# A change to a kernel

A Trainium2 kernel in raw Bass. Each change is traced through the code before it is run; then its result is given, and at the end why.

## The inputs

The reference program's inputs, by name, type and shape:

~~~text
x: float32 [8, 256, 256]
ctx_1024: float32 [8, 256, 256]
g_xattn: float32 [1]
g_ffn: float32 [1]
L0_xattn_Wq: float32 [256, 256]
L0_xattn_Wk: float32 [256, 256]
L0_xattn_Wv: float32 [256, 256]
L0_ffn_clip_x: float32 [1]
L0_ffn_clip_down: float32 [1]
L0_ffn_w_gate: float32 [704, 256]
L0_ffn_w_up: float32 [704, 256]
L0_ffn_w_down: float32 [256, 704]
~~~

## The kernel

This version passes the check below. Parts that the changes do not touch are left out, as marked.

~~~python
from contextlib import ExitStack
import concourse.bass as bass
from concourse import mybir
P = 128
F32 = mybir.dt.float32
BF16 = mybir.dt.bfloat16
I16 = mybir.dt.int16
ALU = mybir.AluOpType
ACT = mybir.ActivationFunctionType
AX = mybir.AxisListType
B, S, D, I = 8, 256, 256, 704
KT = D // P
QT = S // P
NT = B * QT
HALF = B * S // 2
CH = 512
FULL = I // P
REST = I - FULL * P
# ... lines 19 to 25 stand in the diff
MASKED = -1e30
SCORE_SCALE = float(D) ** -0.5
# ... lines 28 to 35 stand in the diff
    assert S == 256 and D == 256 and REST == P // 2 and B == 8 and HALF == 2 * CH
    with ExitStack() as stack:
        def sb(name, shape, dt=F32):
            return stack.enter_context(nc.sbuf_tensor(name, shape, dt))
        def sem(name):
            return stack.enter_context(nc.semaphore(name))
        xs = sb("xs", [P, NT, D])
        shared = sb("shared", [P, (2 * FULL + 1) * HALF])
        XC = B * 2 * KT * S
        xc = shared[:, 0:XC].rearrange("p (b n t s) -> p b n t s", b=B, n=2, t=KT)
        wgu = shared[:, XC:XC + SLOTS * 2 * D].rearrange("p (s n d) -> p s n d", s=SLOTS, n=2)
        hid = shared[:].rearrange("p (s n) -> p s n", n=HALF)
# ... lines 48 to 51 left out
        wd = sb("wd", [P, KT, SLOTS * P])
        scalars = sb("scalars", [P, 4])
        tanh_g = sb("tanh_g", [P, 2])
# ... lines 55 to 58 left out
        ident = sb("ident", [P, P])
        ident_bf = sb("ident_bf", [P, P], BF16)
        causal = sb("causal", [P, S])
# ... lines 62 to 76 left out
        r_bc = [sb(f"r_bc{p}", [P, S]) for p in range(2)]
        uT = [sb(f"uT{p}", [P, KT, S]) for p in range(2)]
# ... lines 79 to 81 left out
        neg_scores = [sb(f"neg_scores{p}", [P, S + P]) for p in range(2)]
        probs0 = [sb(f"probs0_{p}", [P, S]) for p in range(2)]
        probs1 = [sb(f"probs1_{p}", [P, P]) for p in range(2)]
        vh = [sb(f"vh{p}", [P, QT, D]) for p in range(2)]
        xn2 = sb("xn2", [P, NT, D])
# ... lines 87 to 92 left out
        wmax = sb("wmax", [P, SLOTS, 2])
        wscale = sb("wscale", [P, SLOTS, 2])
        winv = sb("winv", [P, SLOTS, 2])
        wgu_i16 = sb("wgu_i16", [P, 2, 2, D], I16)
        wgu_q = sb("wgu_q", [P, SLOTS, 2, D], BF16)
        wdmax = sb("wdmax", [P, KT])
        wdscale = sb("wdscale", [P, KT])
        wdinv = sb("wdinv", [P, KT])
# ... lines 101 to 109 stand in the diff
        act_inv = sb("act_inv", [P, 2])
        gu_scale = sb("gu_scale", [P, SLOTS, 2])
        ints = sb("ints", [P, HQ_BUFS * (2 * FULL + 1) * P], I16)
        xq_i16 = sb("xq_i16", [P, KT, B * S], I16)
        xq = sb("xq", [P, KT, B * S], BF16)
        silu0 = sb("silu0", [P, HALF])
# ... lines 116 to 122 stand in the diff
        ps = stack.enter_context(nc.psum_tensor("ps", [P, 8, CH], F32))
        U, V0, V1, SC, AT, X2, RB, WT = range(8)
        VB = (V0, V1, WT, V0, V1, WT, V0, V1)
        TB = (U, V0, V1, SC, X2, WT, AT, RB)
        TURN_ORDER = (5, 0, 1, 2, 4, 3, 6, 7)
        def bank(n):
            return ps[:, n, :]
        def bank2(n):
            return ps[:, n, :].rearrange("p (t d) -> p t d", t=2)
        def inverse2(b):
            return rstd2[:, b] if b < LAST - 1 else xfactor[:, B - 2 + QT * (b - B + 2):B - 2 + QT * (b - B + 3)]
        def xn2_rows(b):
            return xn2[:, QT * b:QT * (b + 1), :]
        def turned(b):
            return TURN_ORDER.index(b) + 1
        def ctxT(b):
            return xc[:, b, 0]
        def xT(b):
# ... lines 141 to 152 stand in the diff
        wv_g_ready = sem("wv_g_ready")
        scalars_here = sem("scalars_here")
        c_here = [sem(f"c_here{b}") for b in range(2)]
        xT0_here = [sem(f"xT0_here{e}") for e in range(KT)]
        xT1_here = sem("xT1_here")
        xc_here = [sem(f"xc_here{b}") for b in range(2, B)]
        x_here = [sem(f"x_here{n}") for n in range(5)]
# ... lines 160 to 166 stand in the diff
        tanh_done = sem("tanh_done")
        exp_clip_done = sem("exp_clip_done")
        clip_step = sem("clip_step")
# ... lines 170 to 179 left out
        rbc_ready = sem("rbc_ready")
# ... lines 181 to 208 left out
        wdscale_done = sem("wdscale_done")
        wdinv_done = sem("wdinv_done")
        wdint_done = sem("wdint_done")
        wd_q_done = sem("wd_q_done")
        wgu_tr = sem("wgu_tr")
        wguT_ready = sem("wguT_ready")
# ... lines 215 to 222 stand in the diff
        act_scale_done = sem("act_scale_done")
        act_inv_done = sem("act_inv_done")
        gu_scale_done = sem("gu_scale_done")
# ... lines 226 to 232 left out
        silu_done = [sem(f"silu_done{h}") for h in range(2)]
        up_out_done = sem("up_out_done")
        hid_done = [sem(f"hid_done{h}") for h in range(2)]
        hmax_done = sem("hmax_done")
        out_scale_done = sem("out_scale_done")
        hq_int_act = sem("hq_int_act")
# ... lines 239 to 247 stand in the diff
        def x_group(b):
            return 0 if b == 0 else 1 if b == 1 else 1 + b // 2
        block = stack.enter_context(nc.Block())
        @block.sync
        def _(sp):
            def load_x(n):
                b0, b1 = X_GROUPS[n]
                sp.dma_start(xs[:, QT * b0:QT * b1, :], x[:, QT * b0:QT * b1, :]).then_inc(x_here[n], 16)
            def load_xc(b):
                sp.dma_start(xc[:, b], xc_in[b]).then_inc(xc_here[b - 2], 16)
            def load_wgu(n):
                sp.dma_start(wgu[:, 2 * n:2 * n + 2], wgu_in[:, 2 * n:2 * n + 2]).then_inc(wgu_here[n], 16)
            sp.dma_start(wq_sb[:, 0], wq_in[:, 0]).then_inc(wq_here[0], 16)
            sp.dma_start(wk_sb[:], wk_in).then_inc(wk_here, 16)
            sp.dma_start(ctxT(0), xc_in[0, :, 0]).then_inc(c_here[0], 16)
            sp.dma_start(xT(0)[:, 0], xc_in[0, :, 1, 0]).then_inc(xT0_here[0], 16)
            sp.dma_start(xT(1), xc_in[1, :, 1]).then_inc(xT1_here, 16)
            sp.dma_start(ctxT(1), xc_in[1, :, 0]).then_inc(c_here[1], 16)
            sp.wait_ge(wv_here, 16)
# ... lines 267 to 273 left out
            sp.dma_start(wd[:], wd_in).then_inc(wd_here, 16)
            load_xc(5)
            load_wgu(2)
            load_x(4)
            load_xc(6)
# ... lines 279 to 288 stand in the diff
            nc.gpsimd.memset(dense[:], 1.0).then_inc(dense_set, 1)
            nc.gpsimd.memset(ones[:], 1.0).then_inc(ones_set, 1)
            nc.gpsimd.memset(ident[:], 0.0).then_inc(zeroed, 1)
# ... lines 292 to 294 left out
            nc.gpsimd.affine_select(out=ident[:], in_=ident[:], compare_op=ALU.not_equal, fill=1.0, base=0,
                                    pattern=[[-1, P]], channel_multiplier=1).then_inc(consts, 1)
            nc.gpsimd.affine_select(out=causal[:, 0:P], in_=causal[:, 0:P], compare_op=ALU.is_ge, fill=MASKED, base=0,
# ... lines 298 to 304 stand in the diff
                nc.gpsimd.tensor_scalar(var1[:, b], mv1[:, b, :, 1], LN_EPS, 1.0, ALU.add, ALU.mult).then_inc(
                    var1_done, 1)
                pool.wait_ge(var1_done, b + 1)
                nc.gpsimd.tensor_tensor(rstd1[:, b], var1[:, b], minus_half[:], ALU.pow).then_inc(rstd1_done, 1)
            def inverse_deviation2(b):
                pool.wait_ge(mv2_done, b + 1 if b < LAST else B + 1)
                nc.gpsimd.tensor_scalar(var2[:, b], mv2[:, b, :, 1], LN_EPS, 1.0, ALU.add, ALU.mult).then_inc(
# ... lines 312 to 316 left out
            def apply2(b):
                nc.gpsimd.tensor_scalar(neg_mean[:, b], mv2[:, b, :, 0], -1.0, 1.0, ALU.mult, ALU.mult).then_inc(
# ... lines 319 to 321 left out
                for t in range(QT):
                    last = nc.gpsimd.tensor_scalar(xn2[:, QT * b + t, :], xs[:, QT * b + t, :], neg_mean[:, b, t:t + 1],
                                                   rstd2[:, b, t:t + 1], ALU.add, ALU.mult)
# ... lines 325 to 327 left out
            pool.wait_ge(tanh_done, 1)
            pool.wait_ge(wv_here, 16)
            nc.gpsimd.tensor_scalar(wvT_g[:].rearrange("p k d -> p (k d)"), wvT[:].rearrange("p k d -> p (k d)"),
                                    tanh_g[:, 0:1], 1.0, ALU.mult, ALU.mult).then_inc(wv_g_ready, 1)
# ... lines 332 to 342 left out
            for b in (LAST - 1, LAST):
                pool.wait_ge(rstd2_done, b + 1)
                pool.wait_ge(neg_dev_done, QT * (b - LAST + 2))
                for t in range(QT):
                    last = nc.gpsimd.tensor_scalar(xn2[:, QT * b + t, :], neg_dev[:, QT * (b - LAST + 1) + t, :],
                                                   inverse2(b)[:, t:t + 1], -1.0, ALU.mult, ALU.mult)
# ... lines 349 to 351 left out
            nc.gpsimd.tensor_scalar(xq_i16[:, :, 2 * CH:3 * CH], xn2T[:], act_inv[:, 0:1], 1.0, ALU.mult,
                                    ALU.mult).then_inc(xq_int_pool, 1)
            pool.wait_ge(act_scale_done, 1)
            nc.gpsimd.tensor_scalar(gu_scale[:].rearrange("p s n -> p (s n)"), wscale[:].rearrange("p s n -> p (s n)"),
                                    act_scale[:, 0:1], 1.0, ALU.mult, ALU.mult).then_inc(gu_scale_done, 1)
            for i in range(FULL):
                pool.wait_ge(silu_done[1], i + 1)
# ... lines 359 to 379 stand in the diff
                for _ in range(products):
                    nc.tensor.matmul(bank(bk), dense[:].to_broadcast([P, P]), dense[:].to_broadcast([P, CH]), start=True,
                                     stop=True)
            def keep_warm(products, bk):
                for _ in range(products):
                    nc.tensor.matmul(bank(bk)[:, 0:P], ones[:], ones[:], start=True, stop=True)
            def values_tile(b, k):
                weights = wvT_g if b == LAST else wvT
                for e in range(KT):
                    last = nc.tensor.matmul(bank2(VB[b])[:, k, :], ctxT(b)[:, e, k * P:(k + 1) * P], weights[:, e, :],
# ... lines 390 to 411 left out
            def spread_deviation(b):
                pe.wait_ge(rstd1_done, b + 1)
                if b >= 1:
                    pe.wait_ge(rbc_ready, b)
                for t in range(QT):
# ... lines 417 to 428 stand in the diff
                    for f in range(KT):
                        last = nc.tensor.matmul(bank(SC)[:, c0:c0 + n], ctxT(b)[:, f, k * P:(k + 1) * P],
                                                uT[b % 2][:, f, k * P:S], start=(f == 0), stop=(f == KT - 1))
                last.then_inc(scores_done, 1)
            def attend(b):
# ... lines 434 to 438 left out
                nc.tensor.matmul(bank2(AT)[:, 0, :], probs0[p][:, 0:P], vh[p][:, 0, :], start=True, stop=True)
                nc.tensor.matmul(bank2(AT)[:, 1, :], probs0[p][:, P:S], vh[p][:, 0, :], start=True, stop=False)
                nc.tensor.matmul(bank2(AT)[:, 1, :], probs1[p][:], vh[p][:, 1, :], start=False,
                                 stop=True).then_inc(attn_done, 1)
            def transposes2(b):
                pe.wait_ge(xn2_ready, b + 1)
                for e in range(KT):
                    for t in range(QT):
                        last = nc.tensor.transpose(bank2(TB[b])[:, e, t * P:(t + 1) * P],
                                                   xn2[:, QT * b + t, e * P:(e + 1) * P], ident[:])
                last.then_inc(tr2_done, 1)
            def turn_gate_up(n, bk):
                pe.wait_ge(wgu_q_done, 2 * n + 2)
                view = ps[:, bk, :].bitcast(BF16).rearrange("p (s n k i) -> p s n k i", s=2, n=2, k=KT)
# ... lines 453 to 458 left out
            def turn_down(n, bk):
                pe.wait_ge(wd_q_done, 1)
                view = ps[:, bk, :].bitcast(BF16)[:, 0:3 * D].rearrange("p (s h) -> p s h", s=3)
# ... lines 462 to 465 left out
                last.then_inc(wd_tr, 1)
            def spread_max(n, bk):
                pe.wait_ge(clip_diag_done, 2)
                pe.wait_ge(col_max_done, n + 1)
                nc.tensor.matmul(bank(bk)[:, 0:P], col_max[:, n:n + 1].to_broadcast([P, P]), clip_diag[:, n, :],
# ... lines 471 to 474 left out
            for h in range(KT):
                pe.wait_ge(wq_c_ready, h + 1)
                for e, bk in enumerate((X2, AT)):
                    last = nc.tensor.matmul(bank(bk)[:, 0:D], wq_c[:, h, e * P:(e + 1) * P], wk_sb[:, h, :],
# ... lines 479 to 505 left out
                attend(b)
            p = LAST % 2
            pe.wait_ge(vh_ready, LAST - 1)
# ... lines 509 to 516 stand in the diff
            scores(LAST)
# ... lines 518 to 524 stand in the diff
            pe.wait_ge(exp_done, B)
            pe.wait_ge(vh_ready, B)
            nc.tensor.matmul(bank(RB)[:, 0:D], probs0[p][:, 0:P], vh[p][:, 0, :], start=False, stop=True).then_inc(
                attn_done, 1)
            nc.tensor.matmul(bank(SC)[:, 0:D], probs0[p][:, P:S], vh[p][:, 0, :], start=False, stop=False)
            pe.wait_ge(exp_done, B + 1)
            pe.wait_ge(vh_ready, B + 1)
            nc.tensor.matmul(bank(SC)[:, 0:D], probs1[p][:], vh[p][:, 1, :], start=False, stop=True).then_inc(
# ... lines 533 to 538 left out
            keep_warm(WARM_BEFORE_MAX, AT)
            pe.wait_ge(x1_out, 1)
            spread_max(0, RB)
# ... lines 542 to 544 left out
            pe.wait_ge(act_scale_done, 1)
# ... lines 546 to 548 left out
            def gate_banks_read(half):
                return silu_done[half]
            def up_banks_read(half):
                return hid_done[0] if half == 0 else up_out_done
# ... lines 553 to 557 left out
            def hidden(i, half):
                for g, (read, done) in enumerate(((gate_banks_read(half), gate_done[half]),
# ... lines 560 to 562 left out
                    for c in range(2):
                        for k in range(KT):
# ... lines 565 to 567 left out
                            last = nc.tensor.matmul(bank(4 * half + 2 * g + c), wguT[:, i, g, k, :],
                                                    xq[:, k, col:col + CH], start=(k == 0), stop=(k == KT - 1))
                    last.then_inc(done, 1)
            for i in range(FULL):
# ... lines 572 to 575 left out
            pe.wait_ge(silu_done[0], FULL)
            pe.wait_ge(hid_done[0], FULL)
            for c in range(2):
                for g, done in enumerate((gate_done[0], up_done[0])):
                    for half in range(2):
                        rows = slice(half * REST, (half + 1) * REST)
                        for k in range(KT):
                            col = (2 * half + c) * CH
                            last = nc.tensor.matmul(ps[rows, 2 * g + c, :], wguT[:, FULL, g, k, rows],
                                                    xq[:, k, col:col + CH], start=(k == 0), stop=(k == KT - 1))
                    last.then_inc(done, 1)
# ... lines 587 to 615 stand in the diff
            act.dma_start(xs[:, 0:QT, :], x[:, 0:QT, :]).then_inc(x_here[0], 16)
            act.dma_start(wvT[:], wvT_in).then_inc(wv_here, 16)
            act.dma_start(xT(0)[:, 1], xc_in[0, :, 1, 1]).then_inc(xT0_here[1], 16)
            act.dma_start(xs[:, QT:2 * QT, :], x[:, QT:2 * QT, :]).then_inc(x_here[1], 16)
            act.dma_start(scalars[:], scalars_in).then_inc(scalars_here, 16)
            def deviation_out(b):
                act.wait_ge(rb_done, b + 1)
                nc.scalar.copy(r_bc[b % 2][:], bank(RB)[:, 0:S]).then_inc(rbc_ready, 1)
            def exponentials(b):
                p = b % 2
                act.wait_ge(max_done, b + 1)
                first = nc.scalar.activation(probs0[p][:], neg_scores[p][:, 0:S], ACT.Exp, bias=neg_max[:, b, 0:1], scale=-1.0,
                                     accum_out=row_sum[:, b, 0:1])
                if b == LAST:
                    first.then_inc(exp_done, 1)
                    act.wait_ge(max_done, b + 2)
                nc.scalar.activation(probs1[p][:], neg_scores[p][:, S:S + P], ACT.Exp, bias=neg_max[:, b, 1:2],
                                     scale=-1.0, accum_out=row_sum[:, b, 1:2]).then_inc(exp_done, 1)
            def values_out(b):
                act.wait_ge(v_done, b + 1)
                act.wait_ge(inv_sum_done, b + 1)
                for k in range(QT):
                    if b == LAST and k == 1:
                        act.wait_ge(inv_sum_done, b + 2)
                    last = nc.scalar.activation(vh[b % 2][:, k, :], bank2(VB[b])[:, k, :], ACT.Copy,
                                                scale=inv_sum[:, b, k:k + 1])
# ... lines 642 to 644 left out
            def quantise_weights(s):
                p = s % 2
                act.wait_ge(winv_done, s // 2 + 1)
                for g in range(2):
                    last = nc.scalar.activation(wgu_i16[:, p, g, :], wgu[:, s, g, :], ACT.Copy,
                                                scale=winv[:, s, g:g + 1])
                last.then_inc(wint_done, 1)
                act.wait_ge(wint_done, s + 1)
                nc.scalar.copy(wgu_q[:, s].rearrange("p n d -> p (n d)"),
                               wgu_i16[:, p].rearrange("p n d -> p (n d)")).then_inc(wgu_q_done, 1)
            def quantise_down_weights(t):
                act.wait_ge(wdinv_done, 1)
                nc.scalar.activation(wd_i16[:, t, :], wd[:, t, :], ACT.Copy, scale=wdinv[:, t:t + 1]).then_inc(
                    wdint_done, 1)
            def wguT_out(n, bk):
                act.wait_ge(wgu_tr, n + 1)
# ... lines 661 to 677 stand in the diff
            deviation_out(0)
            deviation_out(1)
            act.wait_ge(scalars_here, 16)
            nc.scalar.activation(tanh_g[:], scalars[:, 0:2], ACT.Tanh).then_inc(tanh_done, 1)
            nc.scalar.activation(exp_clip[:], scalars[:, 2:4], ACT.Exp, scale=-1.0).then_inc(exp_clip_done, 1)
# ... lines 683 to 693 left out
                    quantise_weights(2)
                if b == 5:
                    quantise_down_weights(1)
# ... lines 697 to 706 stand in the diff
            nc.scalar.activation(silu0[:, 0:1], scalars[:, 0:1], ACT.Silu).then_inc(silu_loaded, 1)
            act.wait_ge(mv2_done, LAST)
            for t in range(QT):
                nc.scalar.activation(neg_dev[:, t, :], xs[:, NT - 2 * QT + t, :], ACT.Identity,
                                     bias=mv2[:, LAST - 1, t, 0:1], scale=-1.0).then_inc(neg_dev_done, 1)
            for t, bk in enumerate((RB, SC)):
                act.wait_ge(mv2_done, LAST + t + 1)
                nc.scalar.activation(neg_dev[:, QT + t, :], bank(bk)[:, 0:D], ACT.Identity, bias=mv2[:, LAST, t, 0:1],
                                     scale=-1.0).then_inc(neg_dev_done, 1)
            for t, bk in enumerate((RB, SC)):
                nc.scalar.copy(xs[:, NT - QT + t, :], bank(bk)[:, 0:D]).then_inc(x1_out, 1)
            for n, b in enumerate((4, 5)):
                act.wait_ge(tr2_done, turned(b))
                nc.scalar.copy(xn2T[:, :, n * S:(n + 1) * S], bank2(TB[b])).then_inc(xn2T_ready, 1)
            act.wait_ge(act_inv_done, 1)
            for b in (1, 3, 6, 7):
                act.wait_ge(tr2_done, turned(b))
                nc.scalar.activation(xq_i16[:, :, b * S:(b + 1) * S], bank2(TB[b]), ACT.Copy,
                                     scale=act_inv[:, 0:1]).then_inc(xq_int_act, 1)
            def silu_unit(i, half, p):
                act.wait_ge(gate_done[half], i + 1)
                if half == 0 and i > 0:
                    act.wait_ge(hid_done[0], i)
                if half == 1 and i > 1:
                    act.wait_ge(hid_done[1], i - 1)
                dst = silu0 if half == 0 else silu1[p]
                nc.scalar.activation(dst[:], ps[:, 4 * half:4 * half + 2, :].rearrange("p c n -> p (c n)"),
                                     ACT.Silu, scale=gu_scale[:, i, 0:1]).then_inc(silu_done[half], 1)
            def up_out(i, p):
                act.wait_ge(up_done[1], i + 1)
                nc.scalar.activation(up_sb[p][:], ps[:, 6:8, :].rearrange("p c n -> p (c n)"), ACT.Copy,
                                     scale=gu_scale[:, i, 1:2]).then_inc(up_out_done, 1)
            act.wait_ge(gu_scale_done, 1)
            act.wait_ge(silu_loaded, 1)
            for i in range(FULL):
# ... lines 742 to 744 left out
            act.wait_ge(hid_done[0], FULL)
            for c in range(2):
                act.wait_ge(gate_done[0], FULL + c + 1)
# ... lines 748 to 769 stand in the diff
                dve.wait_ge(x_here[x_group(b)], 16)
                for t in range(QT):
                    last = nc.vector.bn_stats(bn1[:, b, t, :], xs[:, QT * b + t, :])
# ... lines 773 to 778 left out
            def scale_queries(b, f):
                dve.wait_ge(u_done, KT * b + f + 1)
                dve.wait_ge(rbc_ready, b + 1)
                nc.vector.tensor_tensor(uT[b % 2][:, f, :], query_bank(b, f), r_bc[b % 2][:],
                                        ALU.mult).then_inc(uT_ready, 1)
            def scale_queries_whole(b):
                dve.wait_ge(u_done, KT * (b + 1))
                dve.wait_ge(rbc_ready, b + 1)
                nc.vector.tensor_tensor(uT[b % 2][:], bank2(U), r_bc[b % 2][:].unsqueeze(1).to_broadcast([P, KT, S]),
                                        ALU.mult).then_inc(uT_ready, KT)
            def row_max(b):
                dve.wait_ge(scores_done, b + 1)
                for k, (c0, n) in enumerate(((0, S), (S, P))):
                    last = nc.vector.tensor_tensor_reduce(neg_scores[b % 2][:, c0:c0 + n], bank(SC)[:, c0:c0 + n],
                                                          causal[:, 0:n], -1.0, -MASKED, ALU.add, ALU.min,
# ... lines 794 to 800 left out
            def residual(b):
                dve.wait_ge(attn_done, b + 1)
                rows = xs[:, QT * b:QT * (b + 1), :].rearrange("p t d -> p (t d)")
                nc.vector.scalar_tensor_tensor(out=rows, in0=bank(AT), scalar=tanh_g[:, 0:1], in1=rows, op0=ALU.mult,
                                               op1=ALU.add).then_inc(x1_done, 1)
            def stats2(b):
                dve.wait_ge(x1_done, b + 1)
                for t in range(QT):
                    last = nc.vector.bn_stats(bn2[:, b, t, :], xs[:, QT * b + t, :])
# ... lines 810 to 824 left out
            def weight_scale(n):
                dve.wait_ge(wmax_done, n + 1)
                nc.vector.tensor_scalar(wscale[:, 2 * n:2 * n + 2], wmax[:, 2 * n:2 * n + 2], 1.0 / QMAX, None,
                                        ALU.mult).then_inc(wscale_done, 1)
# ... lines 829 to 843 left out
            def down_weight_scale():
                dve.wait_ge(wdmax_done, KT)
                nc.vector.tensor_scalar(wdscale[:], wdmax[:], 1.0 / QMAX, None, ALU.mult).then_inc(wdscale_done, KT)
                dve.wait_ge(wdscale_done, KT)
                nc.vector.reciprocal(wdinv[:], wdscale[:]).then_inc(wdinv_done, 1)
            def clip_scales():
                dve.wait_ge(exp_clip_done, 1)
                nc.vector.tensor_scalar(one_exp[:], exp_clip[:], 1.0, None, ALU.add).then_inc(clip_step, 1)
# ... lines 852 to 854 left out
                nc.vector.tensor_scalar(clip_scale[:], sig_clip[:], 1.0 / QMAX, None, ALU.mult).then_inc(clip_step, 1)
                dve.wait_ge(clip_step, 3)
                dve.wait_ge(consts, 2)
                for n in range(2):
                    nc.vector.tensor_scalar(clip_diag[:, n, :], ident[:], clip_scale[:, n:n + 1], None,
                                            ALU.mult).then_inc(clip_diag_done, 1)
# ... lines 861 to 866 left out
            for b in range(LAST):
                if b >= 1:
                    if b == 1:
                        dve.wait_ge(tanh_done, 1)
# ... lines 871 to 893 left out
                if b == LAST - 1:
                    dve.wait_ge(wgu_tr, 3)
                    nc.vector.tensor_copy(wguT[:, 4:6].rearrange("p s n k i -> p (s n k i)"),
                                          ps[:, X2, :].bitcast(BF16)).then_inc(wguT_last, 1)
# ... lines 898 to 907 left out
            for t, bk in enumerate((RB, SC)):
                dve.wait_ge(attn_done, B + t)
                nc.vector.bn_stats(bn2[:, LAST, t, :], bank(bk)[:, 0:D]).then_inc(bn2_done, 1)
# ... lines 911 to 918 left out
            nc.vector.tensor_tensor_reduce(xmax_all[:], xmax[:], xfactor[:], 1.0, 0.0, ALU.mult, ALU.max,
                                           accum_out=col_max[:, 0:1]).then_inc(col_max_done, 1)
            def global_scale(n, bk):
                dve.wait_ge(max_spread, n + 1)
                nc.vector.tensor_reduce(act_scale[:, n:n + 1], bank(bk)[:, 0:P], AX.X, ALU.max).then_inc(
                    act_scale_done, 1)
                dve.wait_ge(act_scale_done, n + 1)
                nc.vector.reciprocal(act_inv[:, n:n + 1], act_scale[:, n:n + 1]).then_inc(act_inv_done, 1)
            global_scale(0, RB)
            def input_ints(b):
                dve.wait_ge(tr2_done, turned(b))
                nc.vector.tensor_scalar(xq_i16[:, :, b * S:(b + 1) * S], bank2(TB[b]), act_inv[:, 0:1], None,
                                        ALU.mult).then_inc(xq_int_dve, 1)
            def input_clip(k, c):
                cols = (slice(None), k, slice(c * CH, (c + 1) * CH))
                nc.vector.tensor_scalar(xq[cols], xq_i16[cols], QMAX, -QMAX - 1, ALU.min, ALU.max).then_inc(
# ... lines 935 to 944 left out
            input_clip(slice(0, KT), 2)
            dve.wait_ge(xq_int_act, 4)
            input_clip(slice(0, KT), 3)
            def product(i):
                dve.wait_ge(up_done[0], i + 1)
                dve.wait_ge(silu_done[0], i + 1)
                nc.vector.scalar_tensor_tensor(
                    out=hid[:, 2 * i, :], in0=ps[:, 2:4, :].rearrange("p c n -> p (c n)"),
                    scalar=gu_scale[:, i, 1:2], in1=silu0[:], op0=ALU.mult, op1=ALU.mult).then_inc(hid_done[0], 1)
            def largest_hidden(n, first, count):
                nc.vector.tensor_reduce(hmax[:, n:n + 1],
                                        hid[:, first:first + count, :].rearrange("p s n -> p (s n)"), AX.X, ALU.max,
# ... lines 957 to 959 left out
            dve.wait_ge(hid_done[0], 1)
            largest_hidden(0, 0, 1)
            for i in range(1, FULL):
                product(i)
                dve.wait_ge(hid_done[1], i)
                dve.wait_ge(hid_done[0], i + 1)
                largest_hidden(i, 2 * i - 1, 2)
            for c in range(2):
                cols = slice(c * CH, (c + 1) * CH)
                dve.wait_ge(up_done[0], FULL + c + 1)
                dve.wait_ge(silu_done[0], FULL + c + 1)
                nc.vector.scalar_tensor_tensor(out=hid[:, 2 * FULL, cols], in0=bank(2 + c),
                                               scalar=gu_scale[:, FULL, 1:2], in1=silu0[:, cols], op0=ALU.mult,
                                               op1=ALU.mult).then_inc(hid_done[0], 1)
            dve.wait_ge(hid_done[1], FULL)
            dve.wait_ge(hid_done[0], FULL + 2)
            largest_hidden(FULL, 2 * FULL - 1, 2)
            dve.wait_ge(hmax_done, FULL + 1)
# ... lines 978 to 1016 stand in the diff
    from concourse.bass_utils import run_bass_kernel_spmd
    given = {name: np.ascontiguousarray(value) for name, value in inputs.items()}
    def turned(a):
        return a.transpose(0, 2, 1).reshape(B, KT, P, S).transpose(0, 2, 1, 3)
    def by_rows(a):
        return a.reshape(KT, P, D).transpose(1, 0, 2)
    def slots(a):
        rest = a[FULL * P:I]
        return np.concatenate([a[0:FULL * P], rest, rest]).reshape(SLOTS, P, D).transpose(1, 0, 2)
    down = given["L0_ffn_w_down"].reshape(KT, P, I).transpose(1, 0, 2)
    scalars = np.concatenate([given[name].reshape(1) for name in
                              ("g_xattn", "g_ffn", "L0_ffn_clip_x", "L0_ffn_clip_down")])
    arrays = {
        "x": given["x"].reshape(NT, P, D).transpose(1, 0, 2),
        "xc": np.stack([turned(given["ctx_1024"]), turned(given["x"])], axis=2),
# ... lines 1032 to 1034 left out
        "scalars": np.broadcast_to(scalars, (P, 4)),
        "wgu": np.stack([slots(given["L0_ffn_w_gate"]), slots(given["L0_ffn_w_up"])], axis=2),
        "wd": np.concatenate([down, down[:, :, FULL * P:I]], axis=2),
    }
    arrays = {f"in_{name}": np.ascontiguousarray(a) for name, a in arrays.items()}
    nc = bacc.Bacc("TRN2", target_bir_lowering=False, num_devices=1)
    args = [nc.dram_tensor(name, a.shape, mybir.dt.from_np(a.dtype), kind="ExternalInput").ap()
            for name, a in arrays.items()]
    out = nc.dram_tensor("out_0", (P, STEPS, 2, D), F32, kind="ExternalOutput").ap()
# ... lines 1044 to 1047 stand in the diff
~~~

## The check

Each version is built for the chip and then run in the instruction-level simulator with its race detector on. The run must end, and the outputs must be finite and agree with the reference within bounds. A version can fail by a data race, a semaphore race, a deadlock, NaN or inf, wrong values, a read of memory that it has not written, or a refusal by the build. The simulator fills memory that was never written with NaN and refuses most reads of bytes that still belong to an earlier tile. The race detector takes semaphore waits and drains, with what follows from them, as order. Queue order serves between TensorE's matmuls and transposes, except in the row-tile case below; on another engine it does not order a compute instruction's write after an earlier compute instruction's read, whatever the distance. It also counts as data races, when nothing orders them, two engines on one PSUM bank and 32-partition quadrant, reads included; two matmuls from different row tiles of one tiling mode into one bank and quadrant; and two Pool instructions in which different Q7 cores both read or both write the same 16 partitions, the cores being counted from each operand's start partition. A wait on an engine's compute instruction covers its earlier compute instructions. Most reads of SBUF or PSUM bytes last written under another tensor's name are refused, padding included.

## Change 1, to the kernel above

~~~diff
--- before.py
+++ after.py
@@ -19,7 +19,6 @@
 SLOTS = FULL + 1
 STEPS = NT // 2
 LAST = B - 1
-OUT_PAIRS = 3
 HQ_BUFS = 3
 QMAX = 127.0
 LN_EPS = 1e-5
@@ -28,8 +27,7 @@
 WARM_AT_START = 10
 WARM_BEFORE_MAX = 2
 WARM_AT_BARRIER2 = 7
-WARM_BEFORE_MAX2 = 15
-FIRST_ACT_SLOTS = 6
+FIRST_SLOTS = 6
 SECOND_ACT_SLOTS = 7
 THIRD_ACT_SLOTS = 7
 def gated_block(nc, x, xc_in, wq_in, wk_in, wvT_in, scalars_in, wgu_in, wd_in, out):
@@ -101,9 +99,7 @@
         wd_i16 = sb("wd_i16", [P, KT, SLOTS * P], I16)
         wd_q = sb("wd_q", [P, KT, SLOTS * P], BF16)
         wguT = sb("wguT", [P, SLOTS, 2, KT, P], BF16)
-        wdT = sb("wdT", [P, FULL, D], BF16)
-        wdT_rest = sb("wdT_rest", [P, 2, D], BF16)
-        wd_row = sb("wd_row", [P, D])
+        wdT = sb("wdT", [P, SLOTS, D], BF16)
         col_max = sb("col_max", [P, 2])
         clip_diag = sb("clip_diag", [P, 2, P])
         act_scale = sb("act_scale", [P, 2])
@@ -116,7 +112,7 @@
         silu1 = [sb(f"silu1_{p}", [P, HALF]) for p in range(2)]
         up_sb = [sb(f"up_sb{p}", [P, HALF]) for p in range(2)]
         hmax = sb("hmax", [P, FULL + 1])
-        out_scale = sb("out_scale", [P, 2, D])
+        out_scale = sb("out_scale", [P, KT])
         hq_i16 = [ints[:, p * (2 * FULL + 1) * P:(p + 1) * (2 * FULL + 1) * P].rearrange("p (s n) -> p s n", n=P)
                   for p in range(HQ_BUFS)]
         hq = [sb(f"hq{p}", [P, 2 * FULL + 1, P], BF16) for p in range(HQ_BUFS)]
@@ -141,12 +137,12 @@
             return xc[:, b, 1]
         def query_bank(b, f):
             return bank(SC)[:, 0:S] if b == 0 and f == 1 else bank2(U)[:, f, :]
-        def x1_pair(c):
-            return xs[:].rearrange("p (s c) d -> p s c d", s=2)[:, :, c, :]
-        def down_bank(c, half):
-            return ps[:, 2 * (c % OUT_PAIRS) + half, 0:D]
-        def down_pair(c):
-            return ps[:, 2 * (c % OUT_PAIRS):2 * (c % OUT_PAIRS) + 2, 0:D]
+        x1T = xn2[:].rearrange("p t d -> p (t d)").rearrange("p (c t n) -> p c t n", c=STEPS, t=KT)
+        X1T_BANKS = (6, 7, 0, 1, 2, 3, 4, 5)
+        def down_half(c, t):
+            if c in (0, STEPS - 1):
+                return ps[:, 6 + t, 0:2 * P]
+            return bank2(c - 1)[:, t, :]
         wq_here = [sem(f"wq_here{h}") for h in range(KT)]
         wk_here = sem("wk_here")
         wv_here = sem("wv_here")
@@ -160,7 +156,6 @@
         wgu_here = [sem(f"wgu_here{n}") for n in range(3)]
         wd_here = sem("wd_here")
         zeroed = sem("zeroed")
-        rest_zeroed = sem("rest_zeroed")
         ones_set = sem("ones_set")
         dense_set = sem("dense_set")
         consts = sem("consts")
@@ -215,8 +210,8 @@
         wguT_last = sem("wguT_last")
         wd_tr = sem("wd_tr")
         wdT_ready = sem("wdT_ready")
-        wd_rb_done = sem("wd_rb_done")
-        wd_row_ready = sem("wd_row_ready")
+        x1_turned = sem("x1_turned")
+        x1T_ready = sem("x1T_ready")
         col_max_done = sem("col_max_done")
         clip_diag_done = sem("clip_diag_done")
         max_spread = sem("max_spread")
@@ -239,9 +234,7 @@
         hq_int_dve = sem("hq_int_dve")
         hq_int_pool = sem("hq_int_pool")
         hq_ready = sem("hq_ready")
-        hq_clipped = sem("hq_clipped")
         down_done = sem("down_done")
-        scaled_done = sem("scaled_done")
         res_done = sem("res_done")
         stored = sem("stored")
         X_GROUPS = ((0, 1), (1, 2), (2, 4), (4, 6), (6, 8))
@@ -279,10 +272,10 @@
             load_xc(7)
             for c in range(STEPS - 1):
                 sp.wait_ge(res_done, c + 1)
-                sp.dma_start(out[:, c], x1_pair(c)).then_inc(stored, 16)
-            for half in range(2):
-                sp.wait_ge(res_done, STEPS + half)
-                sp.dma_start(out[:, STEPS - 1, half], x1_pair(STEPS - 1)[:, half, :]).then_inc(stored, 16)
+                sp.dma_start(out[:, c], x1T[:, c]).then_inc(stored, 16)
+            for t in range(KT):
+                sp.wait_ge(res_done, STEPS + t)
+                sp.dma_start(out[:, STEPS - 1, t], x1T[:, STEPS - 1, t]).then_inc(stored, 16)
             sp.wait_ge(stored, 16 * (STEPS + 1))
         @block.gpsimd
         def _(pool):
@@ -298,7 +291,6 @@
                                     pattern=[[1, P]], channel_multiplier=-1).then_inc(consts, 1)
             pool.wait_ge(consts, 3)
             nc.gpsimd.tensor_copy(ident_bf[:], ident[:]).then_inc(consts, 1)
-            nc.gpsimd.memset(wdT_rest[:], 0.0).then_inc(rest_zeroed, 1)
             nc.gpsimd.memset(xfactor[:], 1.0).then_inc(factors_set, 1)
             def inverse_deviation1(b):
                 pool.wait_ge(mv1_done, b + 1)
@@ -359,21 +351,17 @@
                 pool.wait_ge(up_out_done, i + 1)
                 nc.gpsimd.tensor_tensor(hid[:, 2 * i + 1, :], up_sb[i % 2][:], silu1[i % 2][:],
                                         ALU.mult).then_inc(hid_done[1], 1)
-            pool.wait_ge(wd_row_ready, 1)
-            pool.wait_ge(act_scale_done, 2)
-            for half in range(2):
-                nc.gpsimd.tensor_scalar(out_scale[:, half, :], wd_row[:], act_scale[:, 1:2], 1.0, ALU.mult,
-                                        ALU.mult).then_inc(out_scale_done, 1)
             pool.wait_ge(act_inv_done, 2)
-            nc.gpsimd.tensor_scalar(hq_i16[2][:, THIRD_ACT_SLOTS:, :], hid[:, THIRD_ACT_SLOTS:, 2 * P:3 * P],
-                                    act_inv[:, 1:2], 1.0, ALU.mult, ALU.mult).then_inc(hq_int_pool, 1)
-            pool.wait_ge(hq_int_pool, 1)
-            for c in range(2, STEPS):
-                pool.wait_ge(hq_int_act, c + 2)
-                if c >= HQ_BUFS:
-                    pool.wait_ge(down_done, 2 * (c - HQ_BUFS) + 2)
-                nc.gpsimd.tensor_scalar(hq[c % HQ_BUFS][:], hq_i16[c % HQ_BUFS][:], QMAX, -QMAX - 1, ALU.min, ALU.max).then_inc(
-                    hq_clipped, 1)
+            for c in (2, 3):
+                if c == HQ_BUFS:
+                    pool.wait_ge(hq_ready, 2)
+                nc.gpsimd.tensor_scalar(hq_i16[c % HQ_BUFS][:, THIRD_ACT_SLOTS:, :],
+                                        hid[:, THIRD_ACT_SLOTS:, c * P:(c + 1) * P], act_inv[:, 1:2], 1.0, ALU.mult,
+                                        ALU.mult).then_inc(hq_int_pool, 1)
+                if c == 2:
+                    pool.wait_ge(act_scale_done, 2)
+                    nc.gpsimd.tensor_scalar(out_scale[:], wdscale[:], act_scale[:, 1:2], tanh_g[:, 1:2], ALU.mult,
+                                            ALU.mult).then_inc(out_scale_done, 1)
         @block.tensor
         def _(pe):
             def warm_up(products, bk):
@@ -417,12 +405,6 @@
                     last = nc.tensor.transpose(bank(RB)[:, t * P:(t + 1) * P],
                                                rstd1[:, b, t:t + 1].to_broadcast([P, P]), ident[:])
                 last.then_inc(rb_done, 1)
-            def spread_down_scale():
-                pe.wait_ge(wdscale_done, KT)
-                for t in range(KT):
-                    last = nc.tensor.transpose(bank(RB)[:, S + t * P:S + (t + 1) * P],
-                                               wdscale[:, t:t + 1].to_broadcast([P, P]), ident[:])
-                last.then_inc(wd_rb_done, 1)
             def scores(b):
                 pe.wait_ge(uT_ready, KT * (b + 1))
                 for k, (c0, n) in enumerate(((0, S), (S, P))):
@@ -509,8 +491,6 @@
             turn_gate_up(0, WT)
             scores(LAST - 1)
             project_queries(LAST)
-            pe.wait_ge(rbc_ready, B)
-            spread_down_scale()
             pe.wait_ge(wguT_ready, 1)
             turn_gate_up(1, WT)
             turn_gate_up(2, X2)
@@ -518,7 +498,7 @@
             attend(LAST - 1)
             pe.wait_ge(wguT_ready, 2)
             transposes2(LAST - 2)
-            pe.wait_ge(wd_row_ready, 1)
+            pe.wait_ge(rbc_ready, B)
             nc.tensor.matmul(bank(RB)[:, 0:D], ident[:], xs[:, NT - 2, :], start=True, stop=False)
             pe.wait_ge(max_done, B + 1)
             nc.tensor.matmul(bank(SC)[:, 0:D], ident[:], xs[:, NT - 1, :], start=True, stop=False)
@@ -587,29 +567,53 @@
             pe.wait_ge(silu_done[1], FULL)
             turn_down(0, 4)
             turn_down(1, 5)
+            def turn_x1(c):
+                for t in range(KT):
+                    for half in range(2):
+                        last = nc.tensor.transpose(bank(X1T_BANKS[c])[:, (2 * t + half) * P:(2 * t + half + 1) * P],
+                                                   xs[:, STEPS * half + c, t * P:(t + 1) * P], ident[:])
+                last.then_inc(x1_turned, 1)
             pe.wait_ge(up_out_done, FULL)
-            keep_warm(WARM_BEFORE_MAX2, 6)
+            turn_x1(0)
+            turn_x1(1)
+            pe.wait_ge(silu_done[0], FULL + 2)
+            turn_x1(2)
+            turn_x1(3)
+            pe.wait_ge(hid_done[0], FULL + 2)
+            turn_x1(4)
+            turn_x1(5)
+            pe.wait_ge(wdT_ready, 2)
+            turn_x1(6)
+            turn_x1(7)
+            pe.wait_ge(x1T_ready, 2)
             spread_max(1, 7)
             keep_warm(WARM_AT_BARRIER2, 6)
-            def down(c):
-                if c == 0:
-                    pe.wait_ge(wdT_ready, 4)
-                if c == 1:
-                    pe.wait_ge(hq_ready, 3)
-                if c >= 2:
-                    pe.wait_ge(hq_clipped, c - 1)
-                if c >= OUT_PAIRS:
-                    pe.wait_ge(res_done, c - OUT_PAIRS + 1)
-                for half in range(2):
-                    if c == 0:
-                        pe.wait_ge(hq_ready, half + 1)
-                    dst = down_bank(c, half)
-                    for i in range(FULL):
-                        nc.tensor.matmul(dst, hq[c % HQ_BUFS][:, 2 * i + half, :], wdT[:, i, :], start=(i == 0), stop=False)
-                    nc.tensor.matmul(dst, hq[c % HQ_BUFS][:, 2 * FULL, :], wdT_rest[:, half, :], start=False,
-                                     stop=True).then_inc(down_done, 1)
-            for c in range(STEPS):
-                down(c)
+            def down_products(c, t, slots):
+                cols = slice(t * P, (t + 1) * P)
+                for i in slots:
+                    if i < FULL:
+                        nc.tensor.matmul(down_half(c, t), wdT[:, i, cols],
+                                         hq[c % HQ_BUFS][:, 2 * i:2 * i + 2, :].rearrange("p h n -> p (h n)"),
+                                         start=(i == 0), stop=False)
+                    else:
+                        for half in range(2):
+                            rows = slice(half * REST, (half + 1) * REST)
+                            last = nc.tensor.matmul(down_half(c, t)[:, half * P:(half + 1) * P], wdT[rows, FULL, cols],
+                                                    hq[c % HQ_BUFS][rows, 2 * FULL, :], start=False, stop=True)
+                        last.then_inc(down_done, 1)
+            first = FIRST_SLOTS // 2
+            for part, slots in enumerate((range(0, first), range(first, SLOTS))):
+                pe.wait_ge(hq_ready, part + 1)
+                for t in range(KT):
+                    down_products(0, t, slots)
+            for c in range(1, STEPS):
+                pe.wait_ge(hq_ready, c + 2)
+                if c < STEPS - 1:
+                    pe.wait_ge(x1T_ready, c + 2)
+                else:
+                    pe.wait_ge(res_done, 1)
+                for t in range(KT):
+                    down_products(c, t, range(SLOTS))
         @block.scalar
         def _(act):
             act.dma_start(wq_sb[:, 1], wq_in[:, 1]).then_inc(wq_here[1], 16)
@@ -661,17 +665,13 @@
                 nc.scalar.copy(wguT[:, 2 * n:2 * n + 2].rearrange("p s n k i -> p (s n k i)"),
                                ps[:, bk, :].bitcast(BF16)).then_inc(wguT_ready, 1)
             def wdT_out():
-                act.wait_ge(wd_tr, 1)
-                nc.scalar.copy(wdT[:, 0:3, :].rearrange("p s h -> p (s h)"),
-                               ps[:, 4, :].bitcast(BF16)[:, 0:3 * D]).then_inc(wdT_ready, 1)
-                act.wait_ge(wd_tr, 2)
-                nc.scalar.copy(wdT[:, 3:5, :].rearrange("p s h -> p (s h)"),
-                               ps[:, 5, :].bitcast(BF16)[:, 0:2 * D]).then_inc(wdT_ready, 1)
-                act.wait_ge(rest_zeroed, 1)
-                for half in range(2):
-                    rows = slice(half * REST, (half + 1) * REST)
-                    nc.scalar.copy(wdT_rest[rows, half, :],
-                                   ps[rows, 5, :].bitcast(BF16)[:, 2 * D:3 * D]).then_inc(wdT_ready, 1)
+                for n in range(2):
+                    act.wait_ge(wd_tr, n + 1)
+                    nc.scalar.copy(wdT[:, 3 * n:3 * n + 3, :].rearrange("p s h -> p (s h)"),
+                                   ps[:, 4 + n, :].bitcast(BF16)[:, 0:3 * D]).then_inc(wdT_ready, 1)
+            def x1T_out(c):
+                act.wait_ge(x1_turned, c + 1)
+                nc.scalar.copy(x1T[:, c].rearrange("p t n -> p (t n)"), bank(X1T_BANKS[c])).then_inc(x1T_ready, 1)
             for e, bk in enumerate((X2, AT)):
                 act.wait_ge(a_mm, e + 1)
                 nc.scalar.activation(a_sb[:, e, :], bank(bk)[:, 0:D], ACT.Copy, scale=SCORE_SCALE).then_inc(a_ready, 1)
@@ -697,10 +697,6 @@
             wguT_out(0, WT)
             exponentials(LAST - 1)
             values_out(LAST - 1)
-            act.wait_ge(tanh_done, 1)
-            act.wait_ge(wd_rb_done, 1)
-            nc.scalar.activation(wd_row[:], bank(RB)[:, S:S + D], ACT.Copy, scale=tanh_g[:, 1:2]).then_inc(
-                wd_row_ready, 1)
             wguT_out(1, WT)
             exponentials(LAST)
             values_out(LAST)
@@ -748,22 +744,20 @@
                 nc.scalar.activation(silu0[:, c * CH:(c + 1) * CH], bank(c), ACT.Silu,
                                      scale=gu_scale[:, FULL, 0:1]).then_inc(silu_done[0], 1)
             wdT_out()
+            for c in range(STEPS - 1):
+                x1T_out(c)
             act.wait_ge(act_inv_done, 2)
-            for half in range(2):
-                slots = slice(half, FIRST_ACT_SLOTS, 2)
-                nc.scalar.activation(hq_i16[0][:, slots, :], hid[:, slots, 0:P], ACT.Copy,
+            def hidden_ints(c, s0, s1):
+                nc.scalar.activation(hq_i16[c % HQ_BUFS][:, s0:s1, :], hid[:, s0:s1, c * P:(c + 1) * P], ACT.Copy,
                                      scale=act_inv[:, 1:2]).then_inc(hq_int_act, 1)
-            nc.scalar.activation(hq_i16[1][:, 0:SECOND_ACT_SLOTS, :], hid[:, 0:SECOND_ACT_SLOTS, P:2 * P], ACT.Copy,
-                                 scale=act_inv[:, 1:2]).then_inc(hq_int_act, 1)
-            nc.scalar.activation(hq_i16[2][:, 0:THIRD_ACT_SLOTS, :], hid[:, 0:THIRD_ACT_SLOTS, 2 * P:3 * P], ACT.Copy,
-                                 scale=act_inv[:, 1:2]).then_inc(hq_int_act, 1)
+            hidden_ints(0, 0, 3)
+            hidden_ints(0, FIRST_SLOTS, FIRST_SLOTS + 3)
+            hidden_ints(1, 0, SECOND_ACT_SLOTS)
+            hidden_ints(2, 0, THIRD_ACT_SLOTS)
+            x1T_out(STEPS - 1)
             for c in range(HQ_BUFS, STEPS):
-                if c < HQ_BUFS + 2:
-                    act.wait_ge(hq_ready, c - 1)
-                else:
-                    act.wait_ge(hq_clipped, c - HQ_BUFS - 1)
-                nc.scalar.activation(hq_i16[c % HQ_BUFS][:], hid[:, :, c * P:(c + 1) * P], ACT.Copy,
-                                     scale=act_inv[:, 1:2]).then_inc(hq_int_act, 1)
+                act.wait_ge(hq_ready, c - 1)
+                hidden_ints(c, 0, THIRD_ACT_SLOTS if c == HQ_BUFS else 2 * FULL + 1)
         @block.vector
         def _(dve):
             def stats1(b):
@@ -978,39 +972,48 @@
             nc.vector.tensor_reduce(col_max[:, 1:2], hmax[:], AX.X, ALU.max).then_inc(col_max_done, 1)
             global_scale(1, 7)
             dve.wait_ge(act_inv_done, 2)
-            def scale_out(c):
-                dve.wait_ge(down_done, 2 * c + 2)
-                nc.vector.tensor_tensor(down_pair(c), down_pair(c), out_scale[:], ALU.mult).then_inc(scaled_done, 1)
-            def add_residual(c):
-                dve.wait_ge(scaled_done, c + 1)
-                nc.vector.tensor_tensor(x1_pair(c), down_pair(c), x1_pair(c), ALU.add).then_inc(res_done, 1)
-            for half in range(2):
-                slots = slice(FIRST_ACT_SLOTS + half, 2 * FULL + 1, 2)
-                nc.vector.tensor_scalar(hq_i16[0][:, slots, :], hid[:, slots, 0:P], act_inv[:, 1:2], None,
-                                        ALU.mult).then_inc(hq_int_dve, 1)
-            for half in range(2):
-                slots = slice(half, 2 * FULL + 1, 2)
-                dve.wait_ge(hq_int_dve, half + 1)
-                dve.wait_ge(hq_int_act, half + 1)
-                nc.vector.tensor_scalar(hq[0][:, slots, :], hq_i16[0][:, slots, :], QMAX, -QMAX - 1, ALU.min,
-                                        ALU.max).then_inc(hq_ready, 1)
-                if half == 0:
-                    nc.vector.tensor_scalar(hq_i16[1][:, SECOND_ACT_SLOTS:, :], hid[:, SECOND_ACT_SLOTS:, P:2 * P],
-                                            act_inv[:, 1:2], None, ALU.mult).then_inc(hq_int_dve, 1)
+            def hidden_ints(c, s0, s1):
+                nc.vector.tensor_scalar(hq_i16[c % HQ_BUFS][:, s0:s1, :], hid[:, s0:s1, c * P:(c + 1) * P],
+                                        act_inv[:, 1:2], None, ALU.mult).then_inc(hq_int_dve, 1)
+            def hidden_clip(c, s0, s1):
+                nc.vector.tensor_scalar(hq[c % HQ_BUFS][:, s0:s1, :], hq_i16[c % HQ_BUFS][:, s0:s1, :], QMAX, -QMAX - 1,
+                                        ALU.min, ALU.max).then_inc(hq_ready, 1)
+            def finish(c, t):
+                return nc.vector.scalar_tensor_tensor(out=x1T[:, c, t, :], in0=down_half(c, t),
+                                                      scalar=out_scale[:, t:t + 1], in1=x1T[:, c, t, :], op0=ALU.mult,
+                                                      op1=ALU.add)
+            def finish_step(c):
+                dve.wait_ge(down_done, KT * (c + 1))
+                dve.wait_ge(x1T_ready, c + 1)
+                for t in range(KT):
+                    last = finish(c, t)
+                last.then_inc(res_done, 1)
+            hidden_ints(0, 3, FIRST_SLOTS)
+            hidden_ints(0, FIRST_SLOTS + 3, 2 * FULL + 1)
+            dve.wait_ge(hq_int_dve, 1)
+            dve.wait_ge(hq_int_act, 1)
+            hidden_clip(0, 0, FIRST_SLOTS)
+            hidden_ints(1, SECOND_ACT_SLOTS, 2 * FULL + 1)
+            dve.wait_ge(hq_int_dve, 2)
+            dve.wait_ge(hq_int_act, 2)
+            hidden_clip(0, FIRST_SLOTS, 2 * FULL + 1)
             dve.wait_ge(hq_int_dve, 3)
             dve.wait_ge(hq_int_act, 3)
-            nc.vector.tensor_scalar(hq[1][:], hq_i16[1][:], QMAX, -QMAX - 1, ALU.min, ALU.max).then_inc(hq_ready, 1)
-            dve.wait_ge(out_scale_done, 2)
-            for c in range(STEPS - 1):
-                scale_out(c)
-                add_residual(c)
-            for half in range(2):
-                dve.wait_ge(down_done, 2 * STEPS - 1 + half)
-                nc.vector.tensor_tensor(down_bank(STEPS - 1, half), down_bank(STEPS - 1, half), out_scale[:, half, :],
-                                        ALU.mult).then_inc(scaled_done, 1)
-                dve.wait_ge(scaled_done, STEPS + half)
-                nc.vector.tensor_tensor(x1_pair(STEPS - 1)[:, half, :], down_bank(STEPS - 1, half),
-                                        x1_pair(STEPS - 1)[:, half, :], ALU.add).then_inc(res_done, 1)
+            hidden_clip(1, 0, 2 * FULL + 1)
+            dve.wait_ge(out_scale_done, 1)
+            for c in range(2, STEPS):
+                dve.wait_ge(hq_int_act, c + 2)
+                if c <= HQ_BUFS:
+                    dve.wait_ge(hq_int_pool, c - 1)
+                if c >= HQ_BUFS:
+                    dve.wait_ge(down_done, KT * (c - HQ_BUFS + 1))
+                hidden_clip(c, 0, 2 * FULL + 1)
+                finish_step(c - 2)
+            finish_step(STEPS - 2)
+            dve.wait_ge(x1T_ready, STEPS)
+            for t in range(KT):
+                dve.wait_ge(down_done, KT * (STEPS - 1) + t + 1)
+                finish(STEPS - 1, t).then_inc(res_done, 1)
 def kernel(**inputs):
     import numpy as np
     import concourse.bacc as bacc
@@ -1044,4 +1047,5 @@
     gated_block(nc, *args, out)
     r = run_bass_kernel_spmd(nc, [arrays], core_ids=[0])
     packed = np.asarray(r.results[0]["out_0"])
-    return np.ascontiguousarray(packed.transpose(2, 1, 0, 3)).reshape(np.shape(inputs["x"]))
+    packed = packed.reshape(P, STEPS, KT, 2, P).transpose(3, 1, 4, 2, 0)
+    return np.ascontiguousarray(packed).reshape(np.shape(inputs["x"]))
~~~

### Trace

1. Hunks in order.
 - Constants: OUT_PAIRS, WARM_BEFORE_MAX2 and FIRST_ACT_SLOTS go; FIRST_SLOTS = 6.
 - Buffers: wdT becomes [P, 6, D]; wdT_rest and wd_row go; out_scale becomes [P, 2].
 - Views: x1T over xn2 as [P, 8, 2, 256]; X1T_BANKS; down_half.
 - Semaphores: rest_zeroed, wd_rb_done, wd_row_ready, hq_clipped and scaled_done go; x1_turned and x1T_ready come.
 - SP stores x1T. Pool makes the int tails of c=2,3 and out_scale.
 - PE drops spread_down_scale, adds turn_x1 and swaps the down operands (wdT stationary, hq moving).
 - ACT: wdT_out, x1T_out, hidden_ints. DVE: clips and finish. Host: unpacking.

2. Sizes. FULL=5, REST=64, SLOTS=6, NT=16, STEPS=8, KT=2. xn2 holds 16*256=4096 fp32 and x1T needs 8*2*256=4096, so the view fits. A turned bank takes 2*2*128=512 fp32, one whole bank. wdT grows by 512 B, while wdT_rest (1 KiB), wd_row (1 KiB) and most of out_scale leave, so space shrinks.

3. Turn layout. turn_x1(c) puts xs row tile 8*half+c, columns t*128.., at (2t+half)*128, and x1T[:, c, t, half*128+n] receives it. hid columns are split with half h at tokens h*1024 + c*128 + n, and xs tile 8*half+c covers tokens 1024*half+128*c. These agree. hid slots 2i and 2i+1 are the halves of slot i, and slot 10 holds half 0 in rows 0-63 and half 1 in rows 64-127. down_products joins slots 2i:2i+2 into a 256-column moving operand, and rows of slot 10 per half. That is consistent.

4. Output unpacking. `packed.reshape(P, STEPS, KT, 2, P)` has axes (feature, c, t, half, token); transposed (3,1,4,2,0) gives (half, c, token, t, feature), the token order 1024*half+128*c+n and feature t*128+p. The DRAM tensor (P, 8, 2, 256) matches x1T[:, c] as [P, 2, 256]. The values fit the layout.

5. wdscale[p,t] is the absolute maximum over row t*128+p of w_down divided by 127, per output feature, so it lies on the partition of the transposed output. Two pointer scalars are both fp32. Does Pool know that wdscale and tanh_g are complete? tanh_done is waited earlier on Pool. wdscale is done by DVE before wdinv, long before act_scale_done 2 from DVE's later global_scale; the wait covers DVE's earlier instructions. Closed.

6. Is wdT slot 5 written whole? turn_down(1,5) writes slots 3..5 of bank 5, and the old code read 2D:3D on both row halves, so all 128 rows were written: the slot holds `rest` twice by the host. wdT_out n=1 copies 3 slots of 256, equal to 3*D. The bf16 transposes fill pairs of aligned words. Closed.

7. turn_x1 bank hazards. c=0,1 use banks 6, 7 after up_out_done FULL=5: ACT's last up_out read of 6:8 is covered. c=2,3 use banks 0,1 after silu_done[0] ≥ 7, the two FULL+c+1 Silu reads of banks 0 and 1. c=4,5 use banks 2,3 after hid_done[0] ≥ 7: products on DVE, FULL + 2 increments. c=6,7 use banks 4,5 after wdT_ready 2, both ACT reads of the turned down weights. Are banks 4,5 free of silu earlier? turn_down already waits silu_done[1] FULL. Closed.

8. Order of xs: who last writes xs? Residuals by DVE (x1_done) and rows 14, 15 by ACT copies (x1_out). PE waited `x1_out, 1` before spread_max(0, RB) and `x1_out, QT` after it. turn_x1(6) and (7) read tiles 14 and 15; up_out_done and silu_done are ACT increments issued later than both copies, so they cover them. DVE residuals for b<7 precede DVE's hid_done increments, but turn_x1(0), reading tiles 0 and 8, runs earlier: PE has waited act_scale_done 1, a later DVE instruction. Closed.

9. x1T overwrites xn2: readers are the PE transposes2, for which ACT waited before (tr2_done waits through b = 7), and DVE's `largest2`, which comes before the `act_inv_done` 1 that ACT waited for. ACT waited turned(b) up to 8, on PE's last turn, and Pool's writes were read by these. apply2 on Pool wrote xn2 before. Reads by PE complete before tr2_done. The writes of x1T by ACT follow. Same tensor name. Closed.

10. spread_max(1, 7) waits x1T_ready 2, so bank 7 (c=1) was copied; keep_warm into bank 6 needs c=0 copied, same wait. global_scale reads bank 7 on DVE while PE keeps warm on bank 6, a different bank. Does ACT block? wdT_out waits for wd_tr, then x1T_out(0..6) precede act_inv_done 2. PE's turn_x1 chain depends on wdT_ready 2, which ACT produces first. spread_max needs col_max_done 2 from DVE, which needs only hmax. No cycle.

11. x1T_out(7) runs after hidden_ints(2): bank X1T_BANKS[7]=5. down uses bank 5 as bank2(c-1) with c=6, gated by x1T_ready 8. For c=1: bank 0, which held turn c=2; wait x1T_ready 3. For c: bank c-1 held turn c+1; wait c+2. Matching for c=1..6. For c=0: banks 6 and 7, t apart; global_scale's read of bank 7 precedes hq_ready on DVE. keep_warm was PE's own write. c=7: banks 6,7 again after res_done 1, finish(0) on both. Closed.

12. Accumulation in one bank: for c=1..6 both t halves share bank c-1. t=0 runs its whole chain, then t=1 begins with start=True, which clears bits over the whole bank's quadrants; t=0 is finished, so its data stays. For c=0 the chains interleave, but lie in separate banks 6 and 7. Within a chain, i=0 start over 256 columns, then the rest slot adds half columns with start=False; bits set, so they add.

13. Row tiles. The REST matmuls have K=64: half 0 on rows 0-63, half 1 on rows 64-127, both writing down_half(c,t), columns 0:128 and 128:256, the same bank and all four quadrants. lhsT `wdT[rows, FULL, cols]` and rhs `hq[..][rows, 2*FULL, :]` start at partition 0 for half 0 and at 64 for half 1: row tiles 0 and 64 of one 64-row tiling mode. Does something separate them? The loop issues them back to back:
`for half in range(2): ... last = nc.tensor.matmul(down_half(c, t)[:, half * P:(half + 1) * P], ...)`, with the increment only on `last` and no wait between. The Trainium skill's PSUM page says different row tiles cannot access one bank at the same time, and that two such TensorE writes into one bank and quadrant raise a collision at 4 or more fp32 columns; these write 128. Queue order does not serve across row tiles.

14. Does the passing code do this elsewhere? The hidden REST products use `ps[rows, 2 * g + c, :]` with wguT[:, FULL, g, k, rows]: full K=128 and column tiles 0 and 64, in different quadrants. That is a column tiling, so it offers no precedent. The old down used zero-padded wdT_rest with full 128 rows, which avoided row tiles altogether. A full-K matmul lies between the pairs only before and after, never between the two halves.

15. Remaining DVE checks. hq_ready: c=0 gives 1 and 2, c=1 gives 3, c gives c+2. ACT for c≥3 waits hq_ready c-1, the clip of c-3, before rewriting hq_i16. Pool c=3 uses buffer 0 and waits hq_ready 2. finish_step(c-2) after clip c: clip 3 needs down_done 2 (c=0), reached without finish. The clip of c=7 waits down_done 10; the matmul of c=7 needs res_done 1. No cycle. hq_int_dve's counts 1, 2, 3 match the order.

16. Weighing: layouts, counts and bank handovers close. The unclosed place is the rest-slot pair: two matmuls from row tiles 0 and 64 write one bank and the same quadrants with nothing but queue order between them. It is met on every schedule at the first down step. The forecast is a PSUM bank conflict, a data race.

Verdict before the run: it fails with a data race (chance of passing: 7 in 100).

### Result

The version failed with a data race.

~~~text
PsumBankConflict: PSUM bank conflict (core 0): PE WRITE(ps) and the earlier PE WRITE(ps) both use PSUM bank 6, partitions 0-31, and nothing orders them: the earlier instruction is PE instruction #368 and engine PE is only synchronized with PE instructions through #352. PSUM collision: two Tensor Engine matmuls from different row tiles (stationary operands at SBUF partitions 0 and 64, tiling mode 64x128) write the same PSUM bank quadrant (partitions 0-127 and 0-127) without ordering. The PE array runs different row tiles of one tiling mode concurrently; on trn2 this is NRT error 1004 (PSUM_COLLISION) at 4 or more fp32 columns per matmul and silently wrong sums at 1-2 columns.
Prior Instruction I-755 :  PE Matmult out=[dt.float32@ps_set+3072:[[4096, 128], [1, 128]]] in=[dt.bfloat16@hq0_set+1280:[[1408, 64], [1, 128]], dt.bfloat16@wdT_set+1280:[[1536, 64], [1, 128]]] start_tensor_calc=False stop_tensor_calc=True tile_size=(64, 128) tile_position=(0, 0) 
Current Instruction I-756 :  PE Matmult out=[dt.float32@ps_set+3200:[[4096, 128], [1, 128]]] in=[dt.bfloat16@hq0_set+91392:[[1408, 64], [1, 128]], dt.bfloat16@wdT_set+99584:[[1536, 64], [1, 128]]] start_tensor_calc=False stop_tensor_calc=True tile_size=(64, 128) tile_position=(64, 0)  update:S[down_done]++1
~~~

## Trying a fix

Step 13 found this fault. Instructions I-755 and I-756 are the two REST products of `down_half(0, 0)`, in bank 6, with operands at partitions 0 and 64. The repair tried here removes the row tiles. Waiting between the halves leaves the meeting of t=0 and t=1 in one bank open.

~~~diff
--- before.py
+++ after.py
@@ -100,5 +100,6 @@
         wd_q = sb("wd_q", [P, KT, SLOTS * P], BF16)
         wguT = sb("wguT", [P, SLOTS, 2, KT, P], BF16)
-        wdT = sb("wdT", [P, SLOTS, D], BF16)
+        wdT = sb("wdT", [P, FULL, D], BF16)
+        wdT_rest = sb("wdT_rest", [P, 2, D], BF16)
         col_max = sb("col_max", [P, 2])
         clip_diag = sb("clip_diag", [P, 2, P])
@@ -157,4 +158,5 @@
         wd_here = sem("wd_here")
         zeroed = sem("zeroed")
+        rest_zeroed = sem("rest_zeroed")
         ones_set = sem("ones_set")
         dense_set = sem("dense_set")
@@ -292,4 +294,5 @@
             pool.wait_ge(consts, 3)
             nc.gpsimd.tensor_copy(ident_bf[:], ident[:]).then_inc(consts, 1)
+            nc.gpsimd.memset(wdT_rest[:], 0.0).then_inc(rest_zeroed, 1)
             nc.gpsimd.memset(xfactor[:], 1.0).then_inc(factors_set, 1)
             def inverse_deviation1(b):
@@ -583,5 +586,5 @@
             turn_x1(4)
             turn_x1(5)
-            pe.wait_ge(wdT_ready, 2)
+            pe.wait_ge(wdT_ready, 4)
             turn_x1(6)
             turn_x1(7)
@@ -598,7 +601,6 @@
                     else:
                         for half in range(2):
-                            rows = slice(half * REST, (half + 1) * REST)
-                            last = nc.tensor.matmul(down_half(c, t)[:, half * P:(half + 1) * P], wdT[rows, FULL, cols],
-                                                    hq[c % HQ_BUFS][rows, 2 * FULL, :], start=False, stop=True)
+                            last = nc.tensor.matmul(down_half(c, t)[:, half * P:(half + 1) * P], wdT_rest[:, half, cols],
+                                                    hq[c % HQ_BUFS][:, 2 * FULL, :], start=False, stop=True)
                         last.then_inc(down_done, 1)
             first = FIRST_SLOTS // 2
@@ -668,6 +670,11 @@
                 for n in range(2):
                     act.wait_ge(wd_tr, n + 1)
-                    nc.scalar.copy(wdT[:, 3 * n:3 * n + 3, :].rearrange("p s h -> p (s h)"),
-                                   ps[:, 4 + n, :].bitcast(BF16)[:, 0:3 * D]).then_inc(wdT_ready, 1)
+                    nc.scalar.copy(wdT[:, 3 * n:3 * n + 3 - n, :].rearrange("p s h -> p (s h)"),
+                                   ps[:, 4 + n, :].bitcast(BF16)[:, 0:(3 - n) * D]).then_inc(wdT_ready, 1)
+                act.wait_ge(rest_zeroed, 1)
+                for half in range(2):
+                    rows = slice(half * REST, (half + 1) * REST)
+                    nc.scalar.copy(wdT_rest[rows, half, :],
+                                   ps[rows, 5, :].bitcast(BF16)[:, 2 * D:3 * D]).then_inc(wdT_ready, 1)
             def x1T_out(c):
                 act.wait_ge(x1_turned, c + 1)
~~~

Every down product now spans 128 rows, so queue order serves, and the zero rows of `wdT_rest` cancel the other half's hidden values. ACT waits `rest_zeroed` before its copies; PE waits `wdT_ready` 4, which covers the zeros, the weights and the reads of banks 4 and 5. The buffers grow by 512 bytes per partition against the failing version, still below the passing kernel. The remaining risk is a fault in the rewritten tail that the first one hid, but its counts close. Chance of passing: 88 in 100.

The patched version stopped with an error in the simulator.

~~~text
RuntimeError: I-757: start=False matmul into ps outside an open accumulation group in that PSUM bank (none started, already stopped, or the data belongs to another group): missing start=True?
~~~

### A second try, on top of the first

The first fault is gone: no row-tile conflict is reported, and another fault that it hid now shows, one that the first patch kept. The build numbers now run one higher, for the added Pool `memset`, so I-757 is very likely the second REST product of `down_half(0, 0)`, formerly I-756. The group opens with `start=(i == 0)` over 256 columns. Change 1 closes it by two narrower products, both with `stop=True`. The product for half 0 therefore closes the group, and the product for half 1, with `start=False` in the same bank, finds it "already stopped". The disjoint columns do not help, as the message speaks of the bank. The stop must come only with the last product, half 1. The same line serves every c and t.

~~~diff
--- before.py
+++ after.py
@@ -602,5 +602,5 @@
                         for half in range(2):
                             last = nc.tensor.matmul(down_half(c, t)[:, half * P:(half + 1) * P], wdT_rest[:, half, cols],
-                                                    hq[c % HQ_BUFS][:, 2 * FULL, :], start=False, stop=True)
+                                                    hq[c % HQ_BUFS][:, 2 * FULL, :], start=False, stop=(half == 1))
                         last.then_inc(down_done, 1)
             first = FIRST_SLOTS // 2
~~~

The group now stays open through both REST products and closes with half 1, whose increment DVE awaits. The sums do not change. The next group in a shared bank starts only after that stop, and at c=0 the two open groups lie in banks 6 and 7. The risk is that the simulator follows a stop by columns and still holds columns 0 to 127 open; the bank-wide refusal speaks against it. The later tail has not yet run. Chance of passing: 84 in 100.

The patched version passed the check.

The run confirms that full 128-row operands and one stop, on half 1, pass the check, though the patched version was not run on a chip. The full-row products cure the collision without an added wait between products. The patch gives up the change's one six-slot `wdT`: `wdT_rest`, its `memset` and two ACT copies return, and each rest product again multiplies 64 rows of zeros. The stop hunk alone, without the padding, is untested.

## Why change 1 failed

The deciding rule is on the Trainium skill's PSUM page and in the first message: different row tiles may not access one bank at the same time, and queue order does not separate them. Before change 1, `wdT_rest` padded with zeros kept every down product at the full 128 rows, so no row tiles arose.

The second fault has its own rule, the simulator's: as the message puts it, a product with `start=False` needs an open accumulation group in its bank, so of these rest products, which write the same bank and quadrants, only the last may carry `stop=True`. The old code had one rest product per group, which could carry the stop.

A chip would be harmed by the first fault: the skill page measures error 1004 at 4 or more fp32 columns, and these matmuls write 128. The second would not change its sums, since the same page measures no observable effect of `last_mm`.

The trace in hindsight. The forecast was right; step 13 decided it. Step 14 correctly set the hidden products apart: full K, column tiles, different quadrants.

Step 12 followed the written bits of the rest products, which do add, but passed over their `stop` flags. There lay the second fault, which the first message hid and the first try kept.

Step 8 has a false turn: it lets `turn_x1(0)` run earlier than DVE's `hid_done` increments, but PE has already passed `pe.wait_ge(hid_done[0], FULL)` ahead of the hidden rest products. That wait covers the residuals too, so the step's conclusion stands. Steps 5, 8 and 9 leaned on left-out lines for parts of their waits.

The patched version keeps the turned layout, the output unpacking and the bank handovers of steps 7 and 11, except that the wait before `turn_x1(6)` becomes `wdT_ready, 4` for its four copies. The simulator accepts them there.

To carry over. When a matmul is split by contraction rows into operands starting at different partitions, check whether the pieces, if of one tiling mode, write one PSUM bank and quadrant without a semaphore wait or a drain between them, because TensorE queue order does not separate different row tiles of one tiling mode. When one accumulation group ends in several narrower products on the same bank and quadrants, check also that only the last of them carries the stop.
